# Causal masking of the attention diagonal blocks moved from the score matmuls on TensorE to the exponentials on GpSimd, with the weight loads rearranged around it

A Trainium2 kernel in raw Bass, reviewed for correctness before it was run.

## The reference

~~~python
import numpy as np
import jax
import jax.numpy as jnp
def _softmax(x, axis=-1):
    return jax.nn.softmax(x, axis=axis)
def _gelu(x):
    return jax.nn.gelu(x, approximate=True)
def _silu(x):
    return jax.nn.silu(x)
def _sigmoid(x):
    return jax.nn.sigmoid(x)
def _layernorm(x, axis=-1, eps=1e-05):
    m = jnp.mean(x, axis=axis, keepdims=True)
    v = jnp.var(x, axis=axis, keepdims=True)
    return (x - m) / jnp.sqrt(v + eps)
def _scatter_add(tgt, idx, src, axis=0):
    return tgt.at[idx].add(src)
def _segment_sum(src, seg, n):
    return jax.ops.segment_sum(src, seg, n)
kernel_name = 'mk_seq_postln_d1_jaxref_r4_820253'
def setup_inputs(seed: int=0):
    np.random.seed(seed)
    _w = jnp.asarray
    def _L0_attn_setup():
        import jax, jax.numpy as jnp
        import numpy as np
        _J6 = jnp.array([[0, 0, 0, 0, 0, 1], [0, 0, 0, 0, -1, 0], [0, 0, 0, 1, 0, 0], [0, 0, 1, 0, 0, 0], [0, -1, 0, 0, 0, 0], [1, 0, 0, 0, 0, 0]], dtype=jnp.float32)
        _PAIRS4 = [(0, 1), (0, 2), (0, 3), (1, 2), (1, 3), (2, 3)]
        def exterior(p1, p2):
            parts = [p1[..., i] * p2[..., j] - p1[..., j] * p2[..., i] for i, j in _PAIRS4]
            L = jnp.stack(parts, axis=-1)
            n = jnp.sqrt(jnp.sum(L * L, axis=-1, keepdims=True))
            return L / jnp.maximum(n, 1e-12)
        D, H = (256, 16)
        B, T = (2, 512)
        key = jax.random.key(seed)
        ks = jax.random.split(key, 16)
        s = 0.02
        return {'x': jax.random.normal(ks[0], (B, T, D), dtype=jnp.float32), 'qkv_w': jax.random.normal(ks[1], (D, 3 * D), dtype=jnp.float32) * s, 'qkv_b': jnp.zeros((3 * D,), dtype=jnp.float32), 'w1_write': jax.random.normal(ks[2], (D, 4 * H), dtype=jnp.float32) * s, 'w2_write': jax.random.normal(ks[3], (D, 4 * H), dtype=jnp.float32) * s, 'w1_read': jax.random.normal(ks[4], (D, 4 * H), dtype=jnp.float32) * s, 'w2_read': jax.random.normal(ks[5], (D, 4 * H), dtype=jnp.float32) * s, 'geo_w': jax.random.normal(ks[6], (D, D), dtype=jnp.float32) * s, 'geo_b': jnp.zeros((D,), dtype=jnp.float32), 'gate_w': jax.random.normal(ks[7], (D, H), dtype=jnp.float32) * s, 'gate_b': jnp.zeros((H,), dtype=jnp.float32), 'inc_scale': jnp.ones((H,), dtype=jnp.float32), 'out_w': jax.random.normal(ks[8], (D, D), dtype=jnp.float32) * s, 'out_b': jnp.zeros((D,), dtype=jnp.float32)}
    _L0_attn_in = _L0_attn_setup()
    def _L0_ffn_setup():
        import jax, jax.numpy as jnp
        import numpy as np
        DIM = 256
        HIDDEN = 768
        SCALE = 1.0 / 127.0
        def _dequant(w_int, dtype):
            return w_int.astype(dtype) * jnp.asarray(SCALE, dtype)
        key = jax.random.key(seed)
        k_x, k_g, k_u, k_d = jax.random.split(key, 4)
        x = jax.random.normal(k_x, (4, 512, DIM), dtype=jnp.float32)
        w_gate = jax.random.randint(k_g, (HIDDEN, DIM), -127, 128, dtype=jnp.int32)
        w_up = jax.random.randint(k_u, (HIDDEN, DIM), -127, 128, dtype=jnp.int32)
        w_down = jax.random.randint(k_d, (DIM, HIDDEN), -127, 128, dtype=jnp.int32)
        return {'x': x, 'w_gate': w_gate, 'w_up': w_up, 'w_down': w_down}
    _L0_ffn_in = _L0_ffn_setup()
    _d = {'L0_attn_x': _L0_attn_in['x'], 'L0_attn_qkv_w': _L0_attn_in['qkv_w'], 'L0_attn_qkv_b': _L0_attn_in['qkv_b'], 'L0_attn_w1_write': _L0_attn_in['w1_write'], 'L0_attn_w2_write': _L0_attn_in['w2_write'], 'L0_attn_w1_read': _L0_attn_in['w1_read'], 'L0_attn_w2_read': _L0_attn_in['w2_read'], 'L0_attn_geo_w': _L0_attn_in['geo_w'], 'L0_attn_geo_b': _L0_attn_in['geo_b'], 'L0_attn_gate_w': _L0_attn_in['gate_w'], 'L0_attn_gate_b': _L0_attn_in['gate_b'], 'L0_attn_inc_scale': _L0_attn_in['inc_scale'], 'L0_attn_out_w': _L0_attn_in['out_w'], 'L0_attn_out_b': _L0_attn_in['out_b'], 'L0_ffn_w_gate': _L0_ffn_in['w_gate'], 'L0_ffn_w_up': _L0_ffn_in['w_up'], 'L0_ffn_w_down': _L0_ffn_in['w_down']}
    _x0 = _d['L0_attn_x']
    _d['L0_attn_x'] = jax.random.normal(jax.random.fold_in(jax.random.key(seed), 1), (2, 2048, 256), dtype=_x0.dtype)
    del _x0
    return _d
def reference(L0_attn_x, L0_attn_qkv_w, L0_attn_qkv_b, L0_attn_w1_write, L0_attn_w2_write, L0_attn_w1_read, L0_attn_w2_read, L0_attn_geo_w, L0_attn_geo_b, L0_attn_gate_w, L0_attn_gate_b, L0_attn_inc_scale, L0_attn_out_w, L0_attn_out_b, L0_ffn_w_gate, L0_ffn_w_up, L0_ffn_w_down):
    def _L0_attn_ref(x, qkv_w, qkv_b, w1_write, w2_write, w1_read, w2_read, geo_w, geo_b, gate_w, gate_b, inc_scale, out_w, out_b):
        import jax, jax.numpy as jnp
        import numpy as np
        _J6 = jnp.array([[0, 0, 0, 0, 0, 1], [0, 0, 0, 0, -1, 0], [0, 0, 0, 1, 0, 0], [0, 0, 1, 0, 0, 0], [0, -1, 0, 0, 0, 0], [1, 0, 0, 0, 0, 0]], dtype=jnp.float32)
        _PAIRS4 = [(0, 1), (0, 2), (0, 3), (1, 2), (1, 3), (2, 3)]
        def exterior(p1, p2):
            parts = [p1[..., i] * p2[..., j] - p1[..., j] * p2[..., i] for i, j in _PAIRS4]
            L = jnp.stack(parts, axis=-1)
            n = jnp.sqrt(jnp.sum(L * L, axis=-1, keepdims=True))
            return L / jnp.maximum(n, 1e-12)
        B, T, D = x.shape
        H = inc_scale.shape[0]
        dh = D // H
        scale = dh ** (-0.5)
        qkv = (x @ qkv_w + qkv_b).reshape(B, T, 3, H, dh)
        qkv = jnp.transpose(qkv, (2, 0, 3, 1, 4))
        q, k, v = (qkv[0], qkv[1], qkv[2])
        std_logits = jnp.einsum('bhqd,bhkd->bhqk', q, k) * scale
        x_prev = jnp.concatenate([jnp.zeros((B, 1, D), dtype=x.dtype), x[:, :-1]], axis=1)
        w1 = (x_prev @ w1_write).reshape(B, T, H, 4)
        w2 = (x @ w2_write).reshape(B, T, H, 4)
        write_lines = exterior(w1, w2)
        r1 = (x @ w1_read).reshape(B, T, H, 4)
        r2 = (x @ w2_read).reshape(B, T, H, 4)
        read_lines = exterior(r1, r2)
        J_write = jnp.einsum('bthi,ij->bthj', write_lines, _J6)
        geo_logits = jnp.einsum('bqhi,bkhi->bhqk', read_lines, J_write)
        geo_logits = geo_logits * inc_scale.reshape(1, H, 1, 1)
        mask = jnp.triu(jnp.ones((T, T), dtype=bool), k=1)
        neg = jnp.float32(-jnp.inf)
        std_attn = jax.nn.softmax(jnp.where(mask, neg, std_logits), axis=-1)
        std_out = jnp.einsum('bhqk,bhkd->bqhd', std_attn, v).reshape(B, T, D)
        geo_attn = jax.nn.softmax(jnp.where(mask, neg, geo_logits), axis=-1)
        geo_v = (x @ geo_w + geo_b).reshape(B, T, H, dh)
        geo_out = jnp.einsum('bhqk,bkhd->bqhd', geo_attn, geo_v).reshape(B, T, D)
        gate = jax.nn.sigmoid(x @ gate_w + gate_b)
        gate = jnp.mean(gate, axis=-1, keepdims=True)
        combined = (1.0 - gate) * std_out + gate * geo_out
        return combined @ out_w + out_b
    def _L0_ffn_ref(x, w_gate, w_up, w_down):
        import jax, jax.numpy as jnp
        import numpy as np
        DIM = 256
        HIDDEN = 768
        SCALE = 1.0 / 127.0
        def _dequant(w_int, dtype):
            return w_int.astype(dtype) * jnp.asarray(SCALE, dtype)
        wg = _dequant(w_gate, x.dtype)
        wu = _dequant(w_up, x.dtype)
        wd = _dequant(w_down, x.dtype)
        gate = jnp.einsum('bsd,hd->bsh', x, wg)
        up = jnp.einsum('bsd,hd->bsh', x, wu)
        h = jax.nn.silu(gate) * up
        return jnp.einsum('bsh,dh->bsd', h, wd)
    x = L0_attn_x
    x = _layernorm(x + _L0_attn_ref(x, L0_attn_qkv_w, L0_attn_qkv_b, L0_attn_w1_write, L0_attn_w2_write, L0_attn_w1_read, L0_attn_w2_read, L0_attn_geo_w, L0_attn_geo_b, L0_attn_gate_w, L0_attn_gate_b, L0_attn_inc_scale, L0_attn_out_w, L0_attn_out_b), axis=-1)
    x = _layernorm(x + _L0_ffn_ref(x, L0_ffn_w_gate, L0_ffn_w_up, L0_ffn_w_down), axis=-1)
    return x
_drawn_inputs = setup_inputs
def setup_inputs(seed=0):
    import zlib
    import numpy as np
    out = dict(_drawn_inputs(seed))
    spreads = {'L0_attn_qkv_b': (0.0, 0.383),
     'L0_attn_geo_b': (0.0, 0.36),
     'L0_attn_gate_b': (0.0, 2.0),
     'L0_attn_inc_scale': (1.0, 0.6),
     'L0_attn_out_b': (0.0, 0.1)}
    factors = {'L0_attn_qkv_w': 8.0,
     'L0_attn_w1_write': 8.0,
     'L0_attn_w2_write': 8.0,
     'L0_attn_w1_read': 8.0,
     'L0_attn_w2_read': 8.0,
     'L0_attn_geo_w': 8.0,
     'L0_attn_gate_w': 8.0}
    for name, (base, spread) in spreads.items():
        noise = np.random.default_rng([zlib.crc32(name.encode()), seed]).standard_normal(out[name].shape)
        drawn = base * np.exp(spread * noise) if base else spread * noise
        out[name] = jnp.asarray(drawn.astype(out[name].dtype))
    for name, factor in factors.items():
        out[name] = (out[name] * factor).astype(out[name].dtype)
    return out
~~~

## The kernel before

This version passed the check below.

Parts that the change does not touch are left out, as marked.

~~~python
import concourse.bass as bass
from concourse import mybir
from contextlib import ExitStack
F32 = mybir.dt.float32
BF16 = mybir.dt.bfloat16
I32 = mybir.dt.int32
ALU = mybir.AluOpType
ACT = mybir.ActivationFunctionType
AX = mybir.AxisListType
P = 128
B, T, D, H = 2, 2048, 256, 16
DH = D // H
HID = 768
NK = D // P
CH = 512
NC = B * T // CH
CPB = T // CH
TT = CH // P
NPART = 3
PAIRS = [(0, 1), (0, 2), (0, 3), (1, 2), (1, 3), (2, 3)]
NCOMP = len(PAIRS)
J_SIGN = [1, -1, 1, 1, -1, 1]
SCALE_Q = float(DH) ** -0.5
SCALE_W = 1.0 / 127.0
EPS = 1e-5
MASKED = -1.0e38
GEO_SAFE = 60.0
GEO, DOT = 0, 1
ORDER = (1, 0)
HG = 4
NG = H // HG
PAIRS_IT = B * NG
ITEMS = 2 * PAIRS_IT
NKB = T // P
NQT = T // CH
Q_PARTS = [0, 0, 1, 1, 0, 2]
K_PARTS = [0, 1, 0, 1, 2, 0]
NROW = DH * len(Q_PARTS)
NROWM = NROW + 2
VW = 32
def steps():
    out = []
    for qt in range(NQT):
        for kb in range(0, TT * qt, 2):
            out.append((qt, [(kb, CH), (kb + 1, CH)]))
        for j in (0, 2):
            out.append((qt, [(TT * qt + j, CH - P * j), (TT * qt + j + 1, CH - P * (j + 1))]))
    return out
STEPS = steps()
NSTEP = len(STEPS)
NEX = NSTEP * HG
FIRST_OF = {qt: min(s for s, x in enumerate(STEPS) if x[0] == qt) for qt in range(NQT)}
LAST_OF = {qt: max(s for s, x in enumerate(STEPS) if x[0] == qt) for qt in range(NQT)}
def place(s):
    (_, w0), (_, w1) = STEPS[s][1]
    second = CH if w0 + w1 > CH else w0
    return (0, second), second + w1
def max_tiles():
    out = []
    for h in range(HG):
        for qb in range(NKB):
            end = (qb + 1) * P
            for k0 in range(0, end, CH):
                out.append((h, qb, k0, min(CH, end - k0), k0 + CH >= end))
    return out
MAXT = max_tiles()
NMT = len(MAXT)
NMX = NMT + 1
MT_STEP = NSTEP - 3
def spread(steps_of):
    size = [sum(w for _, w in STEPS[s][1]) if s >= 0 else 0 for s in steps_of]
    cols = [w + (P if d else 0) for _, _, _, w, d in MAXT]
    out, u, done = [], 0, 0
    for i in range(len(steps_of)):
        mine = []
        while u < NMT and done + cols[u] / 2 <= sum(cols) * sum(size[:i + 1]) / sum(size):
            mine.append(u)
            done += cols[u]
# ... lines 79 to 82 left out
_REST = [-1] * (NSTEP - MT_STEP)
_TWO = spread([s for s in range(MT_STEP)] + _REST + [s for s in range(MT_STEP)] + _REST)
MAX_IN_DOT, MAX_IN_GEO = _TWO[:NSTEP], _TWO[NSTEP:]
MAX_IN_FIRST = spread([-1] * 3 + [s for s in range(3, MT_STEP)] + _REST)
COUNT = (2, 1)
NO_MAXIMA = [[] for _ in range(NSTEP)]
MAX_BEFORE = sum(len(u) for u in MAX_IN_DOT)
def build(nc, xt, x, w_qk, b_qk, w_v, w_line, b_v, b_gate, inc, out_w, out_b, wg, wu, wd, out):
    ctx = ExitStack()
    with ctx:
        parts = nc.dram_tensor("parts", (2, 2, B, NPART, H * DH, T), BF16).ap()
        values = nc.dram_tensor("values", (ITEMS, P, NKB, HG * VW), F32).ap()
        heads = nc.dram_tensor("heads", (ITEMS, P, NKB, HG * DH), F32).ap()
        def sb(name, shape, dt=F32):
            return ctx.enter_context(nc.sbuf_tensor(name, shape, dt))
        ident = sb("ident", [P, P])
        ident16 = sb("ident16", [P, P], BF16)
        mask_kq = sb("mask_kq", [P, P], BF16)
        mask_qk = sb("mask_qk", [P, P], BF16)
        gate_z = sb("gate_z", [P, NC * TT, H])
        wide = sb("wide", [P, 1], I32)
        weights = {
            "int": sb("w_int", [P, NK * HID], I32), "gate": sb("wg_f", [P, NK, HID]),
            "up": sb("wu_f", [P, NK, HID]), "down": sb("wd_f", [P, HID // P, D]),
            "out": sb("wo", [P, NK, D]), "out_b": sb("ob", [P, D])}
        first = {
            "q": sb("qa0", [P, HG, T], BF16), "k": sb("ka0", [P, HG, T], BF16),
            "v": sb("va0", [P, NKB, HG * VW]),
            "qk_in": [ctx.enter_context(nc.semaphore(f"qk_in0_{j}")) for j in range(2)],
            "v_in": ctx.enter_context(nc.semaphore("v_in0"))}
        project(nc, xt, w_qk, b_qk, w_v, w_line, b_v, b_gate, inc, parts, values, first,
                ident, ident16, mask_kq, mask_qk, gate_z, wide)
        attend(nc, parts, values, heads, ident, ident16, mask_kq, mask_qk, wide,
               out_w, out_b, wg, wu, wd, weights, first)
        finish(nc, x, heads, gate_z, ident, weights, out)
def load_operands(q, parts, p, kind, q_set, k_set, loaded, which=range(4 * NCOMP)):
    b, g = p // NG, p % NG
    for i in which:
        j, side, n = i // (2 * NCOMP), (i // NCOMP) % 2, i % NCOMP
        src = parts[side, kind, b, (Q_PARTS, K_PARTS)[side][n], bass.ds(g * (HG * DH) + j * 2 * DH, 2 * DH), :]
        q.dma_start((q_set, k_set)[side][n * DH:(n + 1) * DH, 2 * j:2 * j + 2, :],
                    src.rearrange("(h d) t -> d h t", h=2)).then_inc(loaded[j], 16)
def project(nc, xt, w_qk, b_qk, w_v, w_line, b_v, b_gate, inc, parts, values, first,
            ident, ident16, mask_kq, mask_qk, gate_z, wide):
    LN_WRITES = 1 + NCOMP
    LINKS = 7
    NR = 8
    LINE = 4 * H * 4
    NLN = TT * 2 * H
    with ExitStack() as ctx:
        def sb(name, shape, dt=F32):
            return ctx.enter_context(nc.sbuf_tensor(name, shape, dt))
        def pb(name, shape):
            return ctx.enter_context(nc.psum_tensor(name, shape, F32))
        def sem(name):
            return ctx.enter_context(nc.semaphore(name))
# ... lines 139 to 190 left out
        def _(q):
# ... lines 192 to 221 left out
            for tt in range(TT):
                store_v(0, tt)
            with q.Fori(0, NC // 2 - 1) as k:
                for par in range(2):
                    c = 2 * k + 1 + par
# ... lines 227 to 232 left out
            for tt in range(TT):
                store_v(NC - 1, tt)
                store_row(NC - 2, tt)
                load_operands(q, parts, 0, GEO, first["q"], first["k"], first["qk_in"], range(3 * tt, 3 * tt + 3))
            for m in range(4, NR):
                store_row(NC - 2, m)
                load_operands(q, parts, 0, GEO, first["q"], first["k"], first["qk_in"], range(3 * m, 3 * m + 3))
            q.dma_start(first["v"][:, :, :], values[0]).then_inc(first["v_in"], 16)
            for m in range(NR):
                store_row(NC - 1, m)
            for i in range(2):
                q.wait_ge(v_st[i], NC * TT // 2 * 32)
            for m in range(NR):
                q.wait_ge(s_st[m], NC * 16)
        @block.gpsimd
        def _(g):
            g.memset(ident[:, :], 0.0).then_inc(id_ready, 1)
            g.memset(ident16[:, :], 0.0).then_inc(id_ready, 1)
            g.memset(mask_kq[:, :], 0.0).then_inc(id_ready, 1)
            g.memset(mask_qk[:, :], 0.0).then_inc(id_ready, 1)
            for i in range(2):
                g.memset(vn[i][:, :, :], 0.0).then_inc(id_ready, 1)
            g.memset(ln[:, :, :, :, :], 0.0).then_inc(id_ready, 1)
            g.wait_ge(id_ready, 7)
            for i in range(2):
                g.memset(vn[i][:, :, DH:DH + 1], 1.0).then_inc(zero_ready, 1)
            for m in (ident, ident16):
                g.affine_select(out=m[:, :], in_=m[:, :], compare_op=ALU.not_equal, fill=1.0, base=0,
                                pattern=[[-1, P]], channel_multiplier=1).then_inc(id_ready, 1)
            g.affine_select(out=mask_kq[:, :], in_=mask_kq[:, :], compare_op=ALU.is_ge, fill=MASKED,
                            base=0, pattern=[[1, P]], channel_multiplier=-1).then_inc(id_ready, 1)
            g.affine_select(out=mask_qk[:, :], in_=mask_qk[:, :], compare_op=ALU.is_ge, fill=MASKED,
                            base=0, pattern=[[-1, P]], channel_multiplier=1).then_inc(id_ready, 1)
            g.wait_ge(id_ready, 11)
            g.memset(first["k"][NROW:NROWM, :, :], 1.0).then_inc(ones_in, 1)
            g.wait_ge(ones_in, 1)
            with g.Fori(0, NC) as c:
                for m in range(NR):
                    g.wait_ge(p2_done, c * NR + m + 1)
                    g.tensor_tensor(out=sp3[m][:, 2, :], in0=d32[m % 4][:, :],
                                    in1=sp3[m][:, 1, :], op=ALU.subtract).then_inc(p3_done, 1)
        @block.tensor
        def _(pe):
            pe.wait_ge(w_in, 7 * 16)
            pe.wait_ge(id_ready, 11)
            def token_tiles(c, par, loads, head):
                pe.wait_ge(x_in[par], loads * 16)
                for tt in range(TT):
                    if not (head and tt < 2):
                        pe.wait_ge(v_out, c * TT + tt - 1)
                        pe.wait_ge(g_out, (c * TT + tt - 1) * 2)
                    tok = slice(1 + tt * P, 1 + (tt + 1) * P)
                    prev = slice(tt * P, (tt + 1) * P)
                    bank = pn[tt % 2]
                    for k in range(NK):
                        pe.matmul(bank[:, 0, :], xc[par][:, k, tok], wv[:, k, :], start=k == 0, stop=k == NK - 1)
                    for k in range(NK):
# ... lines 290 to 325 left out
        def _(act):
            act.dma_start(bqk[:, :], b_qk).then_inc(w_in, 16)
            act.dma_start(bv[:, :], b_v.partition_broadcast(P)).then_inc(w_in, 16)
            act.dma_start(bg[:, :], b_gate.partition_broadcast(P)).then_inc(w_in, 16)
            act.dma_start(incb[:, :], inc.partition_broadcast(P)).then_inc(w_in, 16)
            act.wait_ge(dve, 2)
            def row_in(c, m, head):
# ... lines 333 to 358 left out
            def line_rows(c, head):
# ... lines 360 to 363 left out
                second_part(c, NR - 1)
            def chunk(c, head, second):
                for tt in range(TT):
                    points(c, tt, head)
                    if not head:
                        second_part(c - 1, tt)
                if not head:
                    line_rows(c - 1, second)
                for m in range(4):
                    row_in(c, m, head)
                lengths(c)
            chunk(0, True, False)
            chunk(1, False, True)
            with act.Fori(2, NC) as c:
                chunk(c, False, False)
            for m in range(4):
                second_part(NC - 1, m)
            line_rows(NC - 1, False)
        @block.vector
        def _(v):
            v.wait_ge(w_in, 7 * 16)
            v.tensor_scalar(bqs[:, 0:2], bqk[:, 0:2], SCALE_Q, None, ALU.mult).then_inc(dve, 1)
            v.tensor_copy(bqs[:, 2:4], bqk[:, 2:4]).then_inc(dve, 1)
            v.tensor_reduce(out=most[:, :], in_=incb[:, :], axis=AX.X, op=ALU.max,
                            apply_absolute_value=True).then_inc(dve, 1)
            v.wait_ge(dve, 3)
            v.tensor_scalar(wide[:, :], most[:, :], GEO_SAFE, None, ALU.is_gt).then_inc(wide_ready, 1)
            v.wait_ge(zero_ready, 2)
            v.wait_ge(id_ready, 11)
            p1, p2 = (gs[:, w, :, :].rearrange("p y (h c) -> p (y h) c", c=4) for w in range(2))
            line_v = line[:, :, :].rearrange("p (t y h) c -> p t y h c", t=TT, y=2)
            def first_rest(c, m, head):
                v.wait_ge(row_act, (c * NR + m + 1) * 2)
                if not (head and m < 4):
                    v.wait_ge(p3_done, c * NR + m - 3)
                v.tensor_tensor(out=d32[m % 4][:, :], in0=t32[m % 4][:, :], in1=sp3[m][:, 0, :],
                                op=ALU.subtract).then_inc(d_done, 1)
            def chunk(c, head, second):
                base = c * LINKS + 3
                for tt in range(TT):
                    v.wait_ge(n_ready, c * TT + tt + 1)
                    if not (head and tt < 2):
                        v.wait_ge(v_st[tt % 2], (c * (TT // 2) + tt // 2) * 32)
                    v.tensor_tensor(out=vn[tt % 2][:, :, 0:DH],
# ... lines 408 to 410 left out
                    if not head:
                        first_rest(c - 1, tt, second)
                if not head:
                    for m in range(4, NR):
                        first_rest(c - 1, m, second)
                v.wait_ge(g_out, (c + 1) * TT * 2)
                v.tensor_tensor(out=gate_z[:, bass.ds(c * TT, TT), :], in0=gz[:, :, :],
                                in1=bg[:, :].unsqueeze(1).to_broadcast([P, TT, H]), op=ALU.add)
                o = 0
# ... lines 420 to 426 left out
                last.then_inc(dve, 1)
                v.wait_ge(dve, base + 1)
                v.tensor_tensor(out=line[:, :, :], in0=prod_a[:, :, :], in1=prod_b[:, :, :],
                                op=ALU.subtract).then_inc(dve, 1)
                v.wait_ge(dve, base + 2)
                v.tensor_tensor(out=sq[:, :, :], in0=line[:, :, :], in1=line[:, :, :], op=ALU.mult)\
                 .then_inc(dve, 1)
                v.wait_ge(dve, base + 3)
                v.tensor_reduce(out=sum6[:, :], in_=sq[:, :, :], axis=AX.X, op=ALU.add).then_inc(dve, 1)
                v.wait_ge(dve, base + 4)
                if not head:
                    v.wait_ge(nrm_ready, c)
                v.tensor_scalar(ss[:, :], sum6[:, :], 1e-24, None, ALU.max).then_inc(ss_ready, 1)
                v.wait_ge(nrm_ready, c + 1)
                v.reciprocal(rn[:, :, :, :].rearrange("p t y h -> p (t y h)"), nrm[:, :]).then_inc(dve, 1)
                v.wait_ge(dve, base + 5)
                v.tensor_tensor(out=rinc[:, :, :], in0=rn[:, :, 1, :],
                                in1=incb[:, :].unsqueeze(1).to_broadcast([P, TT, H]), op=ALU.mult)\
                 .then_inc(dve, 1)
                v.wait_ge(dve, base + 6)
                v.tensor_scalar(rneg[:, :, :], rinc[:, :, :], -1.0, None, ALU.mult).then_inc(dve, 1)
                v.wait_ge(dve, base + 7)
                if not head:
                    v.wait_ge(rows_ready, c * NR)
                v.tensor_tensor(
                    out=ln[:, :, 1, :, 0:NCOMP], in0=line_v[:, :, 0, :, :],
                    in1=rn[:, :, 0, :].unsqueeze(3).to_broadcast([P, TT, H, NCOMP]),
                    op=ALU.mult).then_inc(ln_ready, 1)
                for i in range(NCOMP):
                    v.tensor_tensor(out=ln[:, :, 0, :, NCOMP - 1 - i], in0=line_v[:, :, 1, :, i],
                                    in1=(rinc if J_SIGN[i] > 0 else rneg)[:, :, :],
                                    op=ALU.mult).then_inc(ln_ready, 1)
            chunk(0, True, False)
            chunk(1, False, True)
            with v.Fori(2, NC) as c:
                chunk(c, False, False)
            for m in range(NR):
                first_rest(NC - 1, m, False)
def attend(nc, parts, values, heads, ident, ident16, mask_kq, mask_qk, wide, out_w, out_b, wg, wu, wd, weights,
           first):
    with ExitStack() as ctx:
        def sb(name, shape, dt=F32):
            return ctx.enter_context(nc.sbuf_tensor(name, shape, dt))
        def pb(name, shape):
            return ctx.enter_context(nc.psum_tensor(name, shape, F32))
        def sem(name):
            return ctx.enter_context(nc.semaphore(name))
        qa = [first["q"]] + [sb(f"qa{i}", [P, HG, T], BF16) for i in (1, 2)]
        ka = [first["k"]] + [sb(f"ka{i}", [P, HG, T], BF16) for i in (1, 2)]
        va = [first["v"], sb("va1", [P, NKB, HG * VW])]
        prob = [sb(f"prob{i}", [P, 2 * CH]) for i in range(8)]
        ot = [sb(f"ot{i}", [P, CH]) for i in range(2)]
        rz = sb("rz", [P, TT * HG])
        on = [sb(f"on{i}", [P, TT, HG * DH]) for i in range(2)]
        mp = [sb(f"mp{i}", [P, HG * NKB, NKB * P // CH]) for i in range(2)]
        negm = sb("negm", [P, P])
        mrow = sb("mrow", [HG * NKB, 2, P], BF16)
        ex = pb("ex", [P, 2, 2 * CH])
        mx = pb("mx", [P, 2, CH])
# ... lines 486 to 488 left out
        m_in = sem("m_in")
        ones_ready = sem("ones_ready")
        ex_ready = sem("ex_ready")
        ex_done = sem("ex_done")
        pv_step = sem("pv_step")
        ot_ready = sem("ot_ready")
        tr_done = sem("tr_done")
        rz_ready = sem("rz_ready")
        on_ready = sem("on_ready")
        on_st = [sem(f"on_st{i}") for i in range(2)]
        mx_ready = [sem(f"mx_ready{i}") for i in range(2)]
        mx_free = [sem(f"mx_free{i}") for i in range(2)]
        negm_ready = [sem(f"negm_ready{i}") for i in range(2)]
        mrow_ready = sem("mrow_ready")
        w_load = sem("w_load")
        w_conv = sem("w_conv")
        passed = sem("sp_passed2")
        block = ctx.enter_context(nc.Block())
        @block.sync
        def _(q):
            def load_qk(p, kind, which):
                load_operands(q, parts, p, kind, qa[which], ka[which], qk_in[which])
            def load_v(it, kind):
                q.dma_start(va[kind][:, :, :], values[it]).then_inc(v_in[kind], 16)
            def store(it, qt):
                q.wait_ge(on_ready, it * NQT + qt + 1)
                q.sem_inc(passed, 1)
                q.dma_start(heads[it, :, qt * TT:(qt + 1) * TT, :],
                            on[qt % 2][:, :, :]).then_inc(on_st[qt % 2], 16)
            def rows(it, which):
                q.wait_ge(mrow_ready, it + 1)
                q.sem_inc(passed, 1)
                for i in range(2):
                    q.dma_start(qa[which][NROW + i:NROW + i + 1, :, :].rearrange("p h (k t) -> p (h k) t", t=P),
                                mrow[:, i, :]).then_inc(m_in, 16)
            def item(p, kind, par, first, last):
                it = 2 * p + kind
                head, tail = first and kind == GEO, last and kind == DOT
                if not (last or tail):
                    if not head:
                        q.wait_ge(ex_ready, it * NEX)
                        q.sem_inc(passed, 1)
                    load_qk(p + 1, 1 - kind, 2 - par if kind == GEO else 0)
                if not head:
                    store(it - 1, NQT - 1)
                if not tail:
                    if not head:
                        q.wait_ge(pv_step, it * NSTEP)
                        q.sem_inc(passed, 1)
                    load_v(it + 1, 1 - kind)
                for qt in range(NQT - 1):
                    store(it, qt)
                if not tail:
                    rows(it + 1, 1 + par if kind == GEO else 0)
            def pair(p, par, first, last):
                item(p, GEO, par, first, last)
                item(p, DOT, par, first, last)
            rows(0, 0)
            load_qk(0, DOT, 1)
            pair(0, 0, True, False)
            with q.Fori(0, PAIRS_IT // 2 - 1) as k:
                pair(2 * k + 1, 1, False, False)
                pair(2 * k + 2, 0, False, False)
            pair(PAIRS_IT - 1, 1, False, True)
            store(ITEMS - 1, NQT - 1)
            for i in range(2):
                q.wait_ge(on_st[i], ITEMS * NQT // 2 * 16)
        @block.gpsimd
        def _(g):
            g.memset(negm[:, :], 0.0).then_inc(ones_ready, 1)
            for i in range(2):
                g.wait_ge(ones_ready, i + 1)
                g.memset(mp[i][:, :, :], MASKED).then_inc(ones_ready, 1)
            for i in (1, 2):
                g.wait_ge(ones_ready, i + 2)
                g.memset(ka[i][NROW:NROWM, :, :], 1.0).then_inc(ones_ready, 1)
            g.dma_start(weights["out"][:, :, :], out_w.rearrange("(k p) n -> p k n", p=P)).then_inc(w_load, 16)
            g.dma_start(weights["out_b"][:, :], out_b.partition_broadcast(P)).then_inc(w_load, 16)
            g.wait_ge(ones_ready, 5)
            g.wait_ge(w_load, 32)
            for i, (name, src) in enumerate((("gate", wg), ("up", wu), ("down", wd))):
                n = src.shape[0] // P
                raw = weights["int"][:, :].rearrange("p (k n) -> p k n", k=n)
                if i:
                    g.wait_ge(w_conv, i)
                g.dma_start(raw, src.rearrange("(k p) n -> p k n", p=P)).then_inc(w_load, 16)
                g.wait_ge(w_load, (i + 3) * 16)
                g.tensor_copy(weights[name][:, :, :], raw).then_inc(w_conv, 1)
            g.wait_ge(w_conv, 3)
        @block.tensor
        def _(pe):
            is_wide = pe.value_load(wide[0:1, 0:1], min_val=0, max_val=1)
            def scores(it, which, s, h, head):
                n = s * HG + h
                slot = n % 2
                if not (head and n < 2):
                    pe.wait_ge(ex_done, it * NEX + n - 1)
                qt, blocks = STEPS[s]
                at, _ = place(s)
                for (kb, w), c0 in zip(blocks, at):
                    dst = ex[:, slot, c0:c0 + w]
                    on_diagonal = kb >= TT * qt
                    last = pe.matmul(dst, ka[which][0:NROWM, h, kb * P:(kb + 1) * P],
                                     qa[which][0:NROWM, h, (qt + 1) * CH - w:(qt + 1) * CH],
                                     start=True, stop=not on_diagonal)
                    if on_diagonal:
                        last = pe.matmul(dst[:, 0:P], ident16[:, :], mask_kq[:, :], start=False, stop=True)
                last.then_inc(ex_ready, 1)
            def max_tile(p, kind, which, use, u):
                h, qb, k0, w, on_diagonal = MAXT[u]
                if qb == 0 and h % 2 == 0:
                    pe.wait_ge(qk_in[which][h // 2], use * 12 * 16)
                if u >= 2:
                    pe.wait_ge(mx_free[kind], p * (NMX * COUNT[kind]) + (u - 1) * COUNT[kind])
                dst = mx[:, u % 2, 0:w]
                last = pe.matmul(dst, qa[which][0:NROW, h, qb * P:(qb + 1) * P],
                                 ka[which][0:NROW, h, k0:k0 + w], start=True, stop=not on_diagonal)
                if on_diagonal:
                    last = pe.matmul(dst[:, w - P:w], ident16[:, :], mask_qk[:, :], start=False, stop=True)
                last.then_inc(mx_ready[kind], COUNT[kind])
            def max_rows(p, kind):
                pe.wait_ge(negm_ready[kind], p + 1)
                pe.transpose(mx[:, 0, 0:P], negm[:, :], ident[:, :]).then_inc(mx_ready[kind], COUNT[kind])
            def wide_maxima(p):
                with pe.If(is_wide > 0):
                    for u in range(NMT):
                        max_tile(p, GEO, 0, p + 1, u)
                    max_rows(p, GEO)
            def times_v(it, kind, s, j, head):
                qt, blocks = STEPS[s]
                kb, w = blocks[j]
                at, _ = place(s)
                if j == 0:
                    pe.wait_ge(ex_done, it * NEX + s * HG + HG)
                    if s == 0:
                        pe.wait_ge(v_in[kind], (it // 2 + 1) * 16)
                    if s == FIRST_OF[qt] and not (head and qt < 2):
                        pe.wait_ge(on_ready, it * NQT + qt - 1)
                end = j == 1 and s == LAST_OF[qt]
                for h in range(HG):
                    last = pe.matmul(pv[h * VW:(h + 1) * VW, qt % 2, CH - w:CH],
                                     va[kind][:, kb, h * VW:(h + 1) * VW],
                                     prob[(s * HG + h) % 8][:, at[j]:at[j] + w],
                                     start=kb == 0, stop=end, tile_position=(0, h * VW))
                if j == 1:
                    last.then_inc(pv_step, 1)
            def turn(it, qt):
                pe.wait_ge(ot_ready, it * NQT + qt + 1)
                for i in range(TT):
                    last = pe.transpose(pv[:, qt % 2, i * P:(i + 1) * P], ot[qt % 2][:, i * P:(i + 1) * P],
                                        ident[:, :])
                last.then_inc(tr_done, 1)
            def step(p, kind, par, s, head, maxima, last):
                it = 2 * p + kind
                which = 1 + par if kind == DOT else 0
                mp_of, mpar = (p, par) if kind == GEO else (p + 1, 1 - par)
                later = list(maxima[s])
                each = -(-len(later) // 6)
                def some(n):
                    for _ in range(min(n, len(later))):
                        u = later.pop(0)
                        if u == 0:
                            pe.wait_ge(mrow_ready, 2 * mp_of)
                        if u == MAX_BEFORE and not head:
                            pe.wait_ge(mrow_ready, 2 * mp_of + 1)
                        max_tile(mp_of, DOT, 1 + mpar, mp_of // 2 + 1, u)
                before = (it, kind, s - 1) if s else (it - 1, 1 - kind, NSTEP - 1)
                has_before = not (head and s == 0)
                scores(it, which, s, 0, head)
                some(each)
                scores(it, which, s, 1, head)
                some(each)
                if has_before:
                    times_v(*before, 0, head)
                some(2 * each)
                scores(it, which, s, 2, head)
                some(each)
                scores(it, which, s, 3, head)
                some(each)
                if has_before:
                    times_v(*before, 1, head)
                some(NMT)
                if s == MT_STEP and not last:
                    if kind == GEO:
                        max_rows(p, DOT)
                    else:
                        pe.wait_ge(mx_free[DOT], (p + 1) * NMX + MAX_BEFORE)
                        wide_maxima(p + 1)
                for qt in range(NQT):
                    if s - 2 == LAST_OF[qt]:
                        turn(it, qt)
                if s == 1 and not head:
                    turn(it - 1, NQT - 1)
            def item(p, kind, par, head, maxima, last):
                for j in range(2):
                    if kind == GEO:
                        pe.wait_ge(qk_in[0][j], (p + 1) * 12 * 16)
                    else:
                        pe.wait_ge(qk_in[1 + par][j], (p // 2 + 1) * 12 * 16)
                pe.wait_ge(m_in, (2 * p + kind + 1) * 32)
                for s in range(NSTEP):
                    step(p, kind, par, s, head, maxima, last)
            def pair(p, par, first, last):
                item(p, GEO, par, first, MAX_IN_FIRST if first else MAX_IN_GEO, False)
                if first:
                    pe.wait_ge(ones_ready, 5)
                item(p, DOT, par, False, NO_MAXIMA if last else MAX_IN_DOT, last)
            wide_maxima(0)
# ... lines 697 to 705 left out
        def _(act):
            def item(it, head):
                for n in range(NEX):
                    s = n // HG
                    _, w = place(s)
                    act.wait_ge(ex_ready, it * NEX + n + 1)
                    if n % HG == 0 and not (head and s < 2):
                        act.wait_ge(pv_step, it * NSTEP + s - 1)
                    act.activation(prob[n % 8][:, 0:w], ex[:, n % 2, 0:w], ACT.Exp).then_inc(ex_done, 1)
            item(0, True)
            with act.Fori(1, ITEMS) as it:
                item(it, False)
        @block.vector
        def _(v):
            v.wait_ge(ones_ready, 3)
            is_wide = v.value_load(wide[0:1, 0:1], min_val=0, max_val=1)
            def max_tile(p, kind, u):
# ... lines 723 to 729 left out
            def max_rows(p, kind, first):
# ... lines 731 to 735 left out
                src = mx[0:HG * NKB, 0, 0:P]
                v.tensor_copy(mrow[:, 0, :], src).then_inc(mx_free[kind], COUNT[kind])
                v.wait_ge(mx_free[kind], (p + 1) * (NMX * COUNT[kind]))
                v.tensor_tensor(out=mrow[:, 1, :], in0=src, in1=mrow[:, 0, :], op=ALU.subtract)\
# ... lines 740 to 748 left out
            def take(it, qt, head):
                v.wait_ge(pv_step, it * NSTEP + LAST_OF[qt] + 1)
                if not (head and qt < 2):
                    v.wait_ge(tr_done, it * NQT + qt - 1)
                v.tensor_copy(ot[qt % 2][:, :], pv[:, qt % 2, :]).then_inc(ot_ready, 1)
            def normalise(it, qt, head):
                v.wait_ge(tr_done, it * NQT + qt + 1)
                if not (head and qt < 2):
                    v.wait_ge(on_st[qt % 2], (it * (NQT // 2) + qt // 2) * 16)
                src = pv[:, qt % 2, :].rearrange("p (n w) -> p n w", w=VW)
                v.reciprocal(rz[:, :].unsqueeze(2), src[:, :, DH:DH + 1]).then_inc(rz_ready, 1)
                v.wait_ge(rz_ready, it * NQT + qt + 1)
                v.tensor_tensor(out=on[qt % 2][:, :, :].rearrange("p s (h d) -> p (s h) d", d=DH),
                                in0=src[:, :, 0:DH], in1=rz[:, :].unsqueeze(2).to_broadcast([P, TT * HG, DH]),
                                op=ALU.mult).then_inc(on_ready, 1)
            def item(p, kind, head, maxima, last):
                it = 2 * p + kind
                for s in range(NSTEP):
# ... lines 767 to 792 left out
def finish(nc, x, heads, gate_z, ident, weights, out):
    NT = NC * TT
    NM = HID // P
    FIRST, SECOND = 0, 1
    with ExitStack() as ctx:
        def sb(name, shape, dt=F32):
            return ctx.enter_context(nc.sbuf_tensor(name, shape, dt))
        def pb(name, shape):
            return ctx.enter_context(nc.psum_tensor(name, shape, F32))
        def sem(name):
            return ctx.enter_context(nc.semaphore(name))
# ... lines 804 to 907 left out
        def _(pe):
            def transposes(src):
                for k in range(NK):
                    for tt in range(TT):
# ... lines 912 to 921 left out
            def turn_normed(c, par, mixed_before):
                pe.wait_ge(normed[FIRST], (c + 1) * TT)
                pe.wait_ge(mix_t_ready, mixed_before)
                transposes(y[par]).then_inc(y_turned, 1)
            def out_chunk(c, head, second):
                pe.wait_ge(mix_t_ready, c + 1)
                for tt in range(TT):
# ... lines 929 to 938 left out
            def hidden(c, head):
                pe.wait_ge(y_t_ready, c + 1)
                for m in range(NM):
# ... lines 942 to 947 left out
                    last.then_inc(pg_ready, 1)
            def down(c, tts, has_first):
                if 0 in tts:
                    pe.wait_ge(ht_ready, (c + 1) * NM)
# ... lines 952 to 984 left out
        def _(act):
            act.activation(ez[:, :, :], gate_z[:, :, :], ACT.Exp, scale=-1.0).then_inc(e_ready, 1)
            def mixed_columns(c, head):
                act.wait_ge(mix_turned, c + 1)
# ... lines 989 to 991 left out
            def normed_columns(c, head):
# ... lines 993 to 995 left out
                act.activation(y_t[:, :, :], pt[:, :, :], ACT.Copy).then_inc(y_t_ready, 1)
            def roots(first, second):
                lo, hi = (0 if first is not None else 1), (2 if second is not None else 1)
                if first is not None:
                    act.wait_ge(var_ready[FIRST], first)
                if second is not None:
                    act.wait_ge(var_ready[SECOND], second)
                act.activation(std[:, lo:hi, :], var_eps[:, lo:hi, :], ACT.Sqrt).then_inc(std_ready, 1)
            def round_(c, head, has_first, has_mix):
# ... lines 1005 to 1027 left out
        def _(v):
# ... lines 1029 to 1034 left out
            v.wait_ge(dve, 3)
            v.tensor_scalar(gate[:, :], gsum[:, :], 1.0 / H, None, ALU.mult).then_inc(gate_ready, 1)
            v.tensor_scalar(omg[:, :], gsum[:, :], -1.0 / H, 1.0, ALU.mult, ALU.add).then_inc(gate_ready, 1)
            v.wait_ge(gate_ready, 2)
# ... lines 1039 to 1123 left out
_INPUTS = ("xt", "x", "w_qk", "b_qk", "w_v", "w_line", "b_v", "b_gate", "inc", "out_w", "out_b", "wg", "wu", "wd")
def kernel(**inputs):
# ... lines 1126 to 1146 left out
    for name in _INPUTS:
        arr = np.ascontiguousarray(laid[name])
        arrays[f"in_{name}"] = arr
        args.append(nc.dram_tensor(f"in_{name}", arr.shape, mybir.dt.from_np(arr.dtype), kind="ExternalInput").ap())
    out = nc.dram_tensor("out_0", (B * T, D), F32, kind="ExternalOutput").ap()
# ... lines 1152 to 1155 left out
~~~

## The change

The version drops the extra mask matmul that added a large negative number to each diagonal score block. GpSimd now zeroes the exponentials of future keys in place with one `affine_select` per head and diagonal step, and a new semaphore `masked` releases the value matmuls. The ones rows and the FFN weight loads and conversions, which GpSimd used to do up front, are spread over the first four items. For diagonal steps the first value matmul is issued later, so that TensorE has other work while GpSimd masks.

~~~diff
--- before.py
+++ after.py
@@ -48,8 +48,9 @@
     return out
 STEPS = steps()
 NSTEP = len(STEPS)
 NEX = NSTEP * HG
+DIAGONAL = [s for s, x in enumerate(STEPS) if x[1][0][0] >= TT * x[0]]
 FIRST_OF = {qt: min(s for s, x in enumerate(STEPS) if x[0] == qt) for qt in range(NQT)}
 LAST_OF = {qt: max(s for s, x in enumerate(STEPS) if x[0] == qt) for qt in range(NQT)}
 def place(s):
     (_, w0), (_, w1) = STEPS[s][1]
@@ -96,9 +97,8 @@
         def sb(name, shape, dt=F32):
             return ctx.enter_context(nc.sbuf_tensor(name, shape, dt))
         ident = sb("ident", [P, P])
         ident16 = sb("ident16", [P, P], BF16)
-        mask_kq = sb("mask_kq", [P, P], BF16)
         mask_qk = sb("mask_qk", [P, P], BF16)
         gate_z = sb("gate_z", [P, NC * TT, H])
         wide = sb("wide", [P, 1], I32)
         weights = {
@@ -110,10 +110,10 @@
             "v": sb("va0", [P, NKB, HG * VW]),
             "qk_in": [ctx.enter_context(nc.semaphore(f"qk_in0_{j}")) for j in range(2)],
             "v_in": ctx.enter_context(nc.semaphore("v_in0"))}
         project(nc, xt, w_qk, b_qk, w_v, w_line, b_v, b_gate, inc, parts, values, first,
-                ident, ident16, mask_kq, mask_qk, gate_z, wide)
-        attend(nc, parts, values, heads, ident, ident16, mask_kq, mask_qk, wide,
+                ident, ident16, mask_qk, gate_z, wide)
+        attend(nc, parts, values, heads, ident, ident16, mask_qk, wide,
                out_w, out_b, wg, wu, wd, weights, first)
         finish(nc, x, heads, gate_z, ident, weights, out)
 def load_operands(q, parts, p, kind, q_set, k_set, loaded, which=range(4 * NCOMP)):
     b, g = p // NG, p % NG
@@ -122,9 +122,9 @@
         src = parts[side, kind, b, (Q_PARTS, K_PARTS)[side][n], bass.ds(g * (HG * DH) + j * 2 * DH, 2 * DH), :]
         q.dma_start((q_set, k_set)[side][n * DH:(n + 1) * DH, 2 * j:2 * j + 2, :],
                     src.rearrange("(h d) t -> d h t", h=2)).then_inc(loaded[j], 16)
 def project(nc, xt, w_qk, b_qk, w_v, w_line, b_v, b_gate, inc, parts, values, first,
-            ident, ident16, mask_kq, mask_qk, gate_z, wide):
+            ident, ident16, mask_qk, gate_z, wide):
     LN_WRITES = 1 + NCOMP
     LINKS = 7
     NR = 8
     LINE = 4 * H * 4
@@ -247,24 +247,21 @@
         @block.gpsimd
         def _(g):
             g.memset(ident[:, :], 0.0).then_inc(id_ready, 1)
             g.memset(ident16[:, :], 0.0).then_inc(id_ready, 1)
-            g.memset(mask_kq[:, :], 0.0).then_inc(id_ready, 1)
             g.memset(mask_qk[:, :], 0.0).then_inc(id_ready, 1)
             for i in range(2):
                 g.memset(vn[i][:, :, :], 0.0).then_inc(id_ready, 1)
             g.memset(ln[:, :, :, :, :], 0.0).then_inc(id_ready, 1)
-            g.wait_ge(id_ready, 7)
+            g.wait_ge(id_ready, 6)
             for i in range(2):
                 g.memset(vn[i][:, :, DH:DH + 1], 1.0).then_inc(zero_ready, 1)
             for m in (ident, ident16):
                 g.affine_select(out=m[:, :], in_=m[:, :], compare_op=ALU.not_equal, fill=1.0, base=0,
                                 pattern=[[-1, P]], channel_multiplier=1).then_inc(id_ready, 1)
-            g.affine_select(out=mask_kq[:, :], in_=mask_kq[:, :], compare_op=ALU.is_ge, fill=MASKED,
-                            base=0, pattern=[[1, P]], channel_multiplier=-1).then_inc(id_ready, 1)
             g.affine_select(out=mask_qk[:, :], in_=mask_qk[:, :], compare_op=ALU.is_ge, fill=MASKED,
                             base=0, pattern=[[-1, P]], channel_multiplier=1).then_inc(id_ready, 1)
-            g.wait_ge(id_ready, 11)
+            g.wait_ge(id_ready, 9)
             g.memset(first["k"][NROW:NROWM, :, :], 1.0).then_inc(ones_in, 1)
             g.wait_ge(ones_in, 1)
             with g.Fori(0, NC) as c:
                 for m in range(NR):
@@ -273,9 +270,9 @@
                                     in1=sp3[m][:, 1, :], op=ALU.subtract).then_inc(p3_done, 1)
         @block.tensor
         def _(pe):
             pe.wait_ge(w_in, 7 * 16)
-            pe.wait_ge(id_ready, 11)
+            pe.wait_ge(id_ready, 9)
             def token_tiles(c, par, loads, head):
                 pe.wait_ge(x_in[par], loads * 16)
                 for tt in range(TT):
                     if not (head and tt < 2):
@@ -388,9 +385,9 @@
                             apply_absolute_value=True).then_inc(dve, 1)
             v.wait_ge(dve, 3)
             v.tensor_scalar(wide[:, :], most[:, :], GEO_SAFE, None, ALU.is_gt).then_inc(wide_ready, 1)
             v.wait_ge(zero_ready, 2)
-            v.wait_ge(id_ready, 11)
+            v.wait_ge(id_ready, 9)
             p1, p2 = (gs[:, w, :, :].rearrange("p y (h c) -> p (y h) c", c=4) for w in range(2))
             line_v = line[:, :, :].rearrange("p (t y h) c -> p t y h c", t=TT, y=2)
             def first_rest(c, m, head):
                 v.wait_ge(row_act, (c * NR + m + 1) * 2)
@@ -461,9 +458,9 @@
             with v.Fori(2, NC) as c:
                 chunk(c, False, False)
             for m in range(NR):
                 first_rest(NC - 1, m, False)
-def attend(nc, parts, values, heads, ident, ident16, mask_kq, mask_qk, wide, out_w, out_b, wg, wu, wd, weights,
+def attend(nc, parts, values, heads, ident, ident16, mask_qk, wide, out_w, out_b, wg, wu, wd, weights,
            first):
     with ExitStack() as ctx:
         def sb(name, shape, dt=F32):
             return ctx.enter_context(nc.sbuf_tensor(name, shape, dt))
@@ -499,8 +496,10 @@
         mx_ready = [sem(f"mx_ready{i}") for i in range(2)]
         mx_free = [sem(f"mx_free{i}") for i in range(2)]
         negm_ready = [sem(f"negm_ready{i}") for i in range(2)]
         mrow_ready = sem("mrow_ready")
+        masked = sem("masked")
+        g_passed = sem("g_passed")
         w_load = sem("w_load")
         w_conv = sem("w_conv")
         passed = sem("sp_passed2")
         block = ctx.enter_context(nc.Block())
@@ -558,24 +557,50 @@
             g.memset(negm[:, :], 0.0).then_inc(ones_ready, 1)
             for i in range(2):
                 g.wait_ge(ones_ready, i + 1)
                 g.memset(mp[i][:, :, :], MASKED).then_inc(ones_ready, 1)
-            for i in (1, 2):
-                g.wait_ge(ones_ready, i + 2)
-                g.memset(ka[i][NROW:NROWM, :, :], 1.0).then_inc(ones_ready, 1)
-            g.dma_start(weights["out"][:, :, :], out_w.rearrange("(k p) n -> p k n", p=P)).then_inc(w_load, 16)
-            g.dma_start(weights["out_b"][:, :], out_b.partition_broadcast(P)).then_inc(w_load, 16)
-            g.wait_ge(ones_ready, 5)
-            g.wait_ge(w_load, 32)
-            for i, (name, src) in enumerate((("gate", wg), ("up", wu), ("down", wd))):
-                n = src.shape[0] // P
-                raw = weights["int"][:, :].rearrange("p (k n) -> p k n", k=n)
-                if i:
-                    g.wait_ge(w_conv, i)
+            g.wait_ge(ones_ready, 3)
+            ffn = [(weights[n], src, weights["int"][:, :].rearrange("p (k n) -> p k n", k=src.shape[0] // P))
+                   for n, src in (("gate", wg), ("up", wu), ("down", wd))]
+            def load_weight(i):
+                _, src, raw = ffn[i]
                 g.dma_start(raw, src.rearrange("(k p) n -> p k n", p=P)).then_inc(w_load, 16)
+            def convert_weight(i):
+                dst, _, raw = ffn[i]
                 g.wait_ge(w_load, (i + 3) * 16)
-                g.tensor_copy(weights[name][:, :, :], raw).then_inc(w_conv, 1)
-            g.wait_ge(w_conv, 3)
+                g.tensor_copy(dst[:, :, :], raw).then_inc(w_conv, 1)
+                g.wait_ge(w_conv, i + 1)
+            def aside(it):
+                if it == 0:
+                    for i in (1, 2):
+                        g.wait_ge(masked, (len(DIAGONAL) - TT // 2) * HG)
+                        g.wait_ge(ones_ready, i + 2)
+                        g.memset(ka[i][NROW:NROWM, :, :], 1.0).then_inc(ones_ready, 1)
+                    g.wait_ge(ones_ready, 5)
+                    g.dma_start(weights["out"][:, :, :], out_w.rearrange("(k p) n -> p k n", p=P))\
+                     .then_inc(w_load, 16)
+                    g.dma_start(weights["out_b"][:, :], out_b.partition_broadcast(P)).then_inc(w_load, 16)
+                    g.wait_ge(w_load, 32)
+                else:
+                    convert_weight(it - 1)
+                if it < len(ffn):
+                    load_weight(it)
+            def item(it, has_aside):
+                for s in DIAGONAL:
+                    (_, second), _ = place(s)
+                    for h in range(HG):
+                        n = s * HG + h
+                        g.wait_ge(ex_done, it * NEX + n + 1)
+                        g.sem_inc(g_passed, 1)
+                        two = prob[n % 8][:, 0:2 * second].rearrange("p (b c) -> p b c", b=2)[:, :, 0:P]
+                        g.affine_select(out=two, in_=two, compare_op=ALU.is_ge, fill=0.0, base=0,
+                                        pattern=[[0, 2], [1, P]], channel_multiplier=-1).then_inc(masked, 1)
+                    if has_aside and s == LAST_OF[NQT - 2]:
+                        aside(it)
+            for it in range(len(ffn) + 1):
+                item(it, True)
+            with g.Fori(len(ffn) + 1, ITEMS) as it:
+                item(it, False)
         @block.tensor
         def _(pe):
             is_wide = pe.value_load(wide[0:1, 0:1], min_val=0, max_val=1)
             def scores(it, which, s, h, head):
@@ -586,14 +611,11 @@
                 qt, blocks = STEPS[s]
                 at, _ = place(s)
                 for (kb, w), c0 in zip(blocks, at):
                     dst = ex[:, slot, c0:c0 + w]
-                    on_diagonal = kb >= TT * qt
                     last = pe.matmul(dst, ka[which][0:NROWM, h, kb * P:(kb + 1) * P],
                                      qa[which][0:NROWM, h, (qt + 1) * CH - w:(qt + 1) * CH],
-                                     start=True, stop=not on_diagonal)
-                    if on_diagonal:
-                        last = pe.matmul(dst[:, 0:P], ident16[:, :], mask_kq[:, :], start=False, stop=True)
+                                     start=True, stop=True)
                 last.then_inc(ex_ready, 1)
             def max_tile(p, kind, which, use, u):
                 h, qb, k0, w, on_diagonal = MAXT[u]
                 if qb == 0 and h % 2 == 0:
@@ -618,9 +640,12 @@
                 qt, blocks = STEPS[s]
                 kb, w = blocks[j]
                 at, _ = place(s)
                 if j == 0:
-                    pe.wait_ge(ex_done, it * NEX + s * HG + HG)
+                    if s in DIAGONAL:
+                        pe.wait_ge(masked, (it * len(DIAGONAL) + DIAGONAL.index(s) + 1) * HG)
+                    else:
+                        pe.wait_ge(ex_done, it * NEX + s * HG + HG)
                     if s == 0:
                         pe.wait_ge(v_in[kind], (it // 2 + 1) * 16)
                     if s == FIRST_OF[qt] and not (head and qt < 2):
                         pe.wait_ge(on_ready, it * NQT + qt - 1)
@@ -657,13 +682,16 @@
                 scores(it, which, s, 0, head)
                 some(each)
                 scores(it, which, s, 1, head)
                 some(each)
-                if has_before:
+                late = before[2] in DIAGONAL
+                if has_before and not late:
                     times_v(*before, 0, head)
                 some(2 * each)
                 scores(it, which, s, 2, head)
                 some(each)
+                if has_before and late:
+                    times_v(*before, 0, head)
                 scores(it, which, s, 3, head)
                 some(each)
                 if has_before:
                     times_v(*before, 1, head)
~~~

## The check

The check is the build for the chip, then a run in the instruction-level simulator with its race detector on. The run must end, and the outputs must be finite and agree with the reference within bounds. The ways it can end:

A. it passes
B. a data race: two accesses to the same memory (SBUF, PSUM or DRAM) that nothing orders, a PSUM bank conflict among them
C. a semaphore race: a wait that different increments can meet, or an increment or clear that is not ordered with a wait and can change what the wait sees
D. deadlock or hang: instructions wait on each other for ever, whether the build finds the cycle, the simulator stops, or the run times out
E. NaN or inf turns up in an output or on the way
F. wrong values: finite, but they differ from the reference by more than the check allows
G. a read of memory that was never written or still holds another tile's data, or an access out of bounds
H. the build refuses the kernel: no space, an operand or instruction that the hardware rules do not allow, or a check of the builder such as low-precision accumulation
I. the chip stops the program with an error

## The review, before the run

**Counts.** `STEPS` has 2+4+6+8 = 20 entries, so `NSTEP` = 20, `NEX` = 80 and `ITEMS` = 16. `DIAGONAL` is [0, 1, 4, 5, 10, 11, 18, 19]. GpSimd raises `masked` 8·4 = 32 times an item, 512 in all. TensorE waits for `(it * len(DIAGONAL) + DIAGONAL.index(s) + 1) * HG`. That is 4 for step 0 of item 0 and 512 for step 19 of item 15, each exactly the count after that step's fourth head. GpSimd runs items 0 to 3 unrolled and 4 to 15 in the `Fori`, so all 16 are covered.

**Masked region.** For j = 0 the widths are 512 and 384, so `second` = 512 and the view names columns 0–127 and 512–639. For j = 2 the widths are 256 and 128, so `second` = 256 and the view names 0–127 and 256–383. These are the diagonal squares of the two blocks. Both lie inside the 896 or 384 columns that ScalarE wrote, so nothing unwritten is read. The predicate is c − p ≥ 0 with keys on partitions and queries on columns, the causal rule. The zero step repeats it for both blocks.

**`prob` ordering.** ScalarE writes, then `ex_done` reaches GpSimd's `it * NEX + n + 1`, then `affine_select` raises `masked`, then TensorE reads. The unmasked columns are ordered through the same chain. For reuse, ScalarE waits for `pv_step` at `it * NSTEP + s - 1`, which means step s−2 was multiplied, hence masked. Eighty exponentials an item is a multiple of 8, so the slots line up across items (step 18 with the next step 0).

**Deadlock.** In step s the late `times_v(*before, 0, head)` follows `scores(it, which, s, 2, head)`. That score needs the exponential of (s, 0), which needs PV of s−2, issued at the end of step s−1. GpSimd needs only exponentials of s−1, whose scores were issued earlier. The second half, `times_v(*before, 1, head)`, keeps its place, so `pv_step` rises where VectorE and ScalarE expect it. The `on_ready` wait inside the moved half depends on transposes from earlier steps.

**`aside`.** In item 0, after step 11, `masked` reaches 6·4 = 24, and the wait is (8 − 2)·4 = 24. `ones_ready` goes 3, 4, 5. TensorE waits for 5 only after the GEO item of pair 0, and this work needs nothing from later TensorE steps. The memsets touch partitions 96–97 of `ka[1]` and `ka[2]`. The loads and the maxima touch 0–95.

**Weights.** `w_load` is 32 after the two output tensors, then 48, 64 and 80. `convert_weight(i)` waits for (i+3)·16, so 48, 64, 80 in items 1, 2, 3. The staging tile is refilled only after `g.wait_ge(w_conv, i + 1)`. `it < len(ffn)` stops loading at item 3, and everything is finished before `finish`.

**`id_ready`.** Six memsets plus three selects make 9, and the shown waits were changed from 7 and 11 to 6 and 9.

**PSUM.** Diagonal scores are single matmuls with `start=True, stop=True`. For j = 2 both blocks share a bank. The second start clears only status bits, as the Trainium skill's "PSUM — Partial Sum Buffer" page states, and neither block accumulates afterwards. `ex_ready` now sits on the last real matmul.

**Numerics, the least trusted place.** The exponential now sees future keys, while the subtracted maximum covers only allowed keys. DOT logits have a standard deviation near 0.25·4·6.55 ≈ 6.5. The worst rows are the first few queries of a batch. There an excess of perhaps 40 to 55 is plausible, well below the fp32 overflow near 88. GEO logits are bounded by `inc`, a few units, because both lines have unit length. The select replaces values rather than multiplying, and the row sum comes from the masked tile through the ones column.

**Build.** The instruction is in place on an fp32 SBUF tile, and GpSimd touches no PSUM. Two semaphores are added and one small tile is removed. `g_passed` is never waited on.

A 0.87, B 0.03, C 0.02, D 0.02, E 0.02, F 0.01, G 0.01, H 0.02, I 0.00

Forecast: A

## The result

The version passed the check.

## Which parts matter

Each of these was run through the same check:

- the change without its part at lines 622 to 666 (from `pe.wait_ge(ex_done, it * NEX + s * HG + HG)`) of the kernel before: failed with a data race ("RaceCondition: Single-core race (core 0) / READ(prob0) without proper synchronization with prior op WRITE(prob0) which is Pool instruction #93, but this READ is only synchronized with Pool instructions through #92. / Prior Instruction I-2298 :  PL TensorScalarAffineSelect out=[dt.float32@prob0_set:[[1024, 128], [512, 2], [1, 128]]] in=[R[Pool_zero], dt.float32@prob0_set:[[1024, 128], [512, 2], [1, 128]]] base=0 pattern=[[0, 2], [1, 128]] channel_multiplier=-1 compare_op=AluOpType.is_ge fill_value=nan  update:S[masked]++1")

## Why

The change puts a third engine between ScalarE's write of `prob` and TensorE's read of it. It holds because every access on that path is behind a semaphore with the right count.

**ScalarE to GpSimd to TensorE.** ScalarE raises `ex_done` on each exponential. GpSimd waits with `g.wait_ge(ex_done, it * NEX + n + 1)`, rewrites two 128-column squares in place and raises `masked`. For diagonal steps TensorE waits with `pe.wait_ge(masked, (it * len(DIAGONAL) + DIAGONAL.index(s) + 1) * HG)`. `DIAGONAL` is [0, 1, 4, 5, 10, 11, 18, 19], so each item adds 32. Step 11 of item 0 needs 24, and the last step of item 15 needs 512, which is every increment there is. The columns that GpSimd leaves alone are covered too, because its select came after ScalarE's write.

One run decides this place. With the part from the `ex_done` wait onward left out, the check failed with "READ(prob0) without proper synchronization with prior op WRITE(prob0) which is Pool instruction #93". `ex_done` says only that the exponential is written, not that it is masked. That part also holds the `late` reordering. The message names the missing order, so the wait explains the failure, but no run removes the reordering alone.

**Slot reuse.** `prob[n % 8]` repeats every two steps. ScalarE's `act.wait_ge(pv_step, it * NSTEP + s - 1)` means step s−2 has been multiplied. TensorE multiplied it only after `masked`, so the old wait now also orders ScalarE's overwrite after GpSimd's select.

**Progress.** In step s the delayed `times_v(*before, 0, head)` comes after `scores(it, which, s, 2, head)`. That score needs the exponential of head 0, which needs `pv_step` only through s−2. GpSimd needs exponentials of s−1, whose scores TensorE has already issued. Had ScalarE's wait asked for step s−1, the score would have waited on a multiplication placed behind it (not run).

**The side work.** `aside(0)` runs after step 11, when `masked` can reach the 24 that it waits for. It raises `ones_ready` to 5, which TensorE needs only after the first GEO item. The integer staging tile is refilled only after `g.wait_ge(w_conv, i + 1)`. Dropping that wait would let a DMA overwrite data still being converted (not run).

**Region and values.** `second` is 512 for widths 512 and 384, and 256 for widths 256 and 128. The view therefore starts each block at its own diagonal square, inside columns already written. The zero in `pattern=[[0, 2], [1, P]]` repeats the same triangle for both. Swapping the signs to those of `mask_qk` would have kept the wrong triangle (not run).

**Numerics.** Future keys now pass through the exponential, while the masked maximum excludes them. The select writes 0.0 instead of multiplying, and the denominator comes from the masked tile through the ones column, so finite surplus values leave no trace.

The passing run does not settle larger inputs. If `is_wide` holds, a GEO logit can exceed its row's allowed maximum by up to twice an increment above 60, which is past fp32 range for the exponential. The drawn `inc_scale` has a spread of 0.6 in the logarithm, so this path is very unlikely to be exercised by the check.

## On a chip

The simulator pass does not show that moving the mask saves time: the Trainium skill's "SBUF — State Buffer" page says GpSimd shares an SBUF port pair with VectorE, so selects that read SBUF can block, or be blocked by, VectorE instructions with two SBUF inputs or in a 2-port mode. Large exponentials of future keys come from ScalarE's tables on the chip, and nothing shown tests those values there.

## The review in hindsight

The forecast was right. The step that decided it was the chain in the `prob` paragraph: "ScalarE writes, then `ex_done` reaches GpSimd's `it * NEX + n + 1`, then `affine_select` raises `masked`, then TensorE reads", together with the counts from 4 to 512. The run with that part left out fails on exactly this edge, so the review put its work in the right place.

Its numerics paragraph has two weak steps. It says an excess of "40 to 55 is plausible, well below the fp32 overflow near 88", which is an estimate and not a bound. It also bounds GEO only by the drawn `inc`, without following the `is_wide` path, where the code provides for increments above 60 and the excess can pass 88. The check's inputs almost certainly stay out of that path, so the forecast was not affected, but the paragraph supports these inputs and not the kernel in general.

## What to carry to other kernels

When an engine is inserted between a producer and a consumer of the same buffer, move the consumer's wait to the new engine's semaphore: the old one still counts correctly, yet orders nothing against the in-place rewrite, as the run with the part left out showed. Then check that the new engine itself waits for the whole of the producer's write, including what it leaves alone, and that the producer's reuse wait reaches the new engine through the consumer. When a mask moves from before an exponential to after it, ask how far the unmasked inputs can exceed the subtracted maximum, and whether the mask replaces values or multiplies them.
